# A change to a kernel

A Trainium2 kernel in raw Bass. Each change is traced through the code before it is run; then its result is given, and at the end why.

## The inputs

From the reference program:

~~~python
kernel_name = 'mk_xattn_ffn_d2_seqx_r2_418c9f'
~~~

The reference program's inputs, by name, type and shape:

~~~text
x: float32 [8, 100, 512]
ctx_1024: float32 [8, 722, 512]
L0_xattn_q_w: float32 [512, 512]
L0_xattn_q_b: float32 [512]
L0_xattn_k_w: float32 [512, 512]
L0_xattn_k_b: float32 [512]
L0_xattn_v_w: float32 [512, 512]
L0_xattn_v_b: float32 [512]
L0_xattn_o_w: float32 [512, 512]
L0_xattn_o_b: float32 [512]
L0_ffn_gamma: float32 [512]
L0_ffn_beta: float32 [512]
L0_ffn_Wg: float32 [8, 512]
L0_ffn_bg: float32 [8]
L0_ffn_W1: float32 [8, 2048, 512]
L0_ffn_b1: float32 [8, 2048]
L0_ffn_W2: float32 [8, 512, 2048]
L0_ffn_b2: float32 [8, 512]
L1_xattn_ln_g: float32 [512]
L1_xattn_ln_b: float32 [512]
L1_xattn_Wq: float32 [512, 1024]
L1_xattn_Wkv: float32 [512, 2048]
L1_xattn_Wm: float32 [512, 1024]
L1_xattn_Wo: float32 [1024, 512]
L1_xattn_bo: float32 [512]
L1_ffn_w_router: float32 [8, 512]
L1_ffn_w_gate: float32 [8, 1024, 512]
L1_ffn_w_up: float32 [8, 1024, 512]
L1_ffn_w_down: float32 [8, 512, 1024]
L1_ffn_ln_gamma: float32 [512]
L1_ffn_ln_beta: float32 [512]
~~~

## The kernel

This version passes the check below. Parts that the changes do not touch are left out, as marked.

~~~python
from contextlib import ExitStack
import numpy as np
import concourse.bass as bass
from concourse import mybir
F32 = mybir.dt.float32
F32R = mybir.dt.float32r
I32 = mybir.dt.int32
U32 = mybir.dt.uint32
ALU = mybir.AluOpType
ACT = mybir.ActivationFunctionType
AX = mybir.AxisListType.X
B, T, D, S = 8, 100, 512, 722
# ... lines 13 to 18 left out
H1, HD1 = 16, 64
INNER = H1 * HD1
IC = INNER // 128
KEYS = T + S
MB = [(T + 128 * i, min(128, KEYS - T - 128 * i)) for i in range(-(-S // 128))]
# ... lines 24 to 26 left out
class Steps:
    def __init__(self, eng, sem, first=0):
        self.eng, self.sem, self.first, self.n = eng, sem, first, 0
# ... lines 30 to 32 left out
    def settle(self):
        self.eng.wait_ge(self.sem, self.first + self.n)
# ... lines 35 to 40 left out
        self.ps = ctx.enter_context(nc.psum_tensor("banks", [128, 8, 512], F32))
# ... lines 42 to 51 left out
    def sb(self, ctx, name, shape, dt=F32):
        return ctx.enter_context(self.nc.sbuf_tensor(name, shape, dt))
    def sem(self, name):
        self.sems.append(self.nc.alloc_semaphore(name=name))
        return self.sems[-1]
# ... lines 57 to 60 left out
def after(eng, sem, n):
    if type(n) is not int or n > 0:
        eng.wait_ge(sem, n)
# ... lines 64 to 79 left out
def attention_0(k):
    nc, a, ps = k.nc, k.a, k.ps
    with ExitStack() as c:
# ... lines 83 to 88 left out
        wv, wo = ([k.sb(c, f"a0_{n}_{part}", [128, DC, D], F32R) for part in ("hi", "lo")] for n in ("wv", "wo"))
# ... lines 90 to 98 left out
        yT = [[k.sb(c, f"a0_y{part}{u}", [128, DC, T], F32R) for part in ("hi", "lo")] for u in range(2)]
# ... lines 100 to 114 left out
        made = k.sem("a0_const")
# ... lines 116 to 133 left out
        with nc.Block() as block:
            @block.sync
            def _(sp):
# ... lines 137 to 158 left out
            def _(pool):
                pool.memset(k.ident[:], 0.0).then_inc(made, 1)
                pool.memset(mask[:], 0.0).then_inc(made, 1)
                pool.memset(k.nhalf[:], -0.5).then_inc(made, 1)
                pool.wait_ge(made, 3)
                pool.affine_select(out=k.ident[:], in_=k.ident[:], compare_op=ALU.not_equal, fill=1.0,
                                   base=0, pattern=[[-1, 128]], channel_multiplier=1).then_inc(made, 1)
                pool.affine_select(out=mask[:], in_=mask[:], compare_op=ALU.is_ge, fill=NEG,
                                   base=0, pattern=[[-1, T]], channel_multiplier=1).then_inc(made, 1)
                root(k, pool, rs[:, 0:FIRST], va, ri, 1)
                root(k, pool, rs[:, FIRST:B], va, ri, 2)
                for u in range(2):
                    pool.memset(kD[u][:], 0.0).then_inc(kd_zero, 1)
                pool.memset(zero[:], 0.0).then_inc(zmade, 1)
                pool.wait_ge(zmade, 1)
                for t, n in ((k.rows, PASSES + 1), (k.outs, PASSES)):
                    for r in range(n):
                        pool.dma_start(t[CAP * r:CAP * (r + 1)].rearrange("(p s) d -> p (s d)", p=128),
                                       zero[:]).then_inc(zeroed, 16)
                pool.wait_ge(zeroed, 16 * (2 * PASSES + 1))
            @block.tensor
            def _(pe):
                for n in "t q kk v s y o".split():
                    pe.sem_inc(m[n], AHEAD)
                pe.wait_ge(made, 5)
# ... lines 184 to 197 left out
                def projections(b, u, first=False):
# ... lines 199 to 212 left out
                    pe.wait_ge(m["ys"], done_before(b))
# ... lines 214 to 218 left out
                    mm.then_inc(m["kk"], 1)
                    if first:
# ... lines 221 to 224 left out
                def scores(b, u, part):
                    if part == 0:
                        pe.wait_ge(m["ks"], done(b))
                        pe.wait_ge(m["nm"], b + AHEAD)
                    for g in (2 * part, 2 * part + 1):
                        mm = nc.tensor.matmul(ps[0:T, g, 0:4 * T], qT[u][:, g, :],
                                              kD[u][:, g, :, :].rearrange("p h t -> p (h t)"),
                                              start=True, stop=True)
                    if part == 1:
                        mm.then_inc(m["s"], 1)
# ... lines 235 to 247 left out
                def attended(b, u, last):
                    pe.wait_ge(m["vs"], done(b))
                    if not last:
                        pe.wait_ge(m["ks"], done(b + 1))
                    for g in range(4):
                        pe.wait_ge(pts, 4 * b + g + 3)
                        for h in range(4 * g, 4 * g + 4):
                            mm = nc.tensor.matmul(ps[HD0 * (h % 4):HD0 * (h % 4) + HD0, 4, T * g:T * g + T],
                                                  v[u][:, HD0 * h:HD0 * h + HD0], PT[u][:, h, :],
                                                  start=True, stop=True)
                    mm.then_inc(m["y"], 1)
                def output(b, u, last):
                    pe.wait_ge(m["ys"], done(b))
                    if not last:
                        pe.wait_ge(m["vs"], done(b + 1))
                    pe.wait_ge(wl_done, 2)
                    split_product(yT[u], wo).then_inc(m["o"], 1)
                def head():
                    turn(0, 0, True)
                    projections(0, 0, True)
                    scores(0, 0, 0)
                    scores(0, 0, 1)
                    turn(1, 1)
                def step(n, u, last):
                    projections(n, u)
                    turn_probabilities(n - 1, 1 - u, False)
                    scores(n, u, 0)
                    attended(n - 1, 1 - u, False)
                    scores(n, u, 1)
                    if not last:
                        turn(n + 1, 1 - u)
                    output(n - 1, 1 - u, False)
                def tail(b, u):
                    turn_probabilities(b, u, True)
                    attended(b, u, True)
                    output(b, u, True)
                over_batches(pe.Fori, head, step, tail)
            @block.vector
            def _(dve):
                for n in "xn xT qs ks cl vs nm p ys os".split():
                    dve.sem_inc(m[n], AHEAD)
                stats_own = Steps(dve, own_s)
                for n, some in enumerate((range(FIRST), range(FIRST, B))):
# ... lines 291 to 296 left out
                def normalise_rows(b, u):
                    dve.wait_ge(m["t"], done_before(b))
                    nc.vector.tensor_scalar(xn[u][:], at(k.x, b), at(mv, b)[:, 0:1], rs[:, bass.ds(b, 1)],
# ... lines 300 to 308 left out
                def keys(b, u):
                    dve.wait_ge(m["kk"], done(b))
                    for r in range(4):
                        q = slice(32 * r, 32 * r + 32)
# ... lines 313 to 316 left out
                def values(b, u):
# ... lines 318 to 327 left out
                def attended_low(b, u):
                    dve.wait_ge(m["yh"], done(b))
                    nc.vector.tensor_tensor(yT[u][1][:].rearrange("p c t -> p (c t)"), ps[:, 4, 0:DC * T],
                                            yT[u][0][:].rearrange("p c t -> p (c t)").bitcast(F32), ALU.subtract)\
                        .then_inc(m["ys"], 1)
                def highest(b, u, own, last=False):
                    dve.wait_ge(m["s"], done(b))
                    sc = ps[0:T, 0:4, 0:4 * T].rearrange("p g (h t) -> p g h t", h=4)
                    mk = mask[:].unsqueeze(1).unsqueeze(1).broadcast_to([T, 4, 4, T])
                    dve.wait_ge(m["y"], done_before(b))
                    own.note(nc.vector.tensor_tensor(P[u][:].rearrange("p (g h) t -> p g h t", h=4), sc, mk,
                                                     ALU.add))
                    if not last:
                        rows_turned(b + 1, 1 - u)
                    own.settle()
                    own.link(nc.vector.tensor_reduce(nmax[u][:], P[u][:], AX, ALU.max, negate=True))
                    nc.vector.tensor_scalar(nmax[u][:], nmax[u][:], HD0 ** -0.5, None, ALU.mult)\
                        .then_inc(m["nm"], 1)
                def normalise(b, u, own):
                    dve.wait_ge(m["e"], done(b))
                    own.link(nc.vector.reciprocal(rinv[:], sums[u][:]))
                    nc.vector.tensor_tensor(P[u][:], P[u][:], bc(rinv[:], T), ALU.mult).then_inc(m["p"], 1)
# ... lines 350 to 356 left out
                def head():
# ... lines 358 to 368 left out
                    values(0, 0)
# ... lines 370 to 372 left out
                    highest(0, 0, own)
                    weights_low(2, wo, "o")
                    assert own.n == HEAD
                def step(n, u, last):
                    own = Steps(dve, own_v, HEAD + STEP * (n - 1))
                    queries(n, u)
                    normalise(n - 1, 1 - u, own)
                    keys(n, u)
                    values(n, u)
# ... lines 382 to 385 left out
                    highest(n, u, own, last)
                    add_output(n - 1, own)
                    assert own.n == STEP
                def tail(b, u):
                    own = Steps(dve, own_v, HEAD + STEP * b)
                    normalise(b, u, own)
# ... lines 392 to 394 left out
            @block.scalar
            def _(act):
# ... lines 397 to 407 left out
                def copy_turned(b, u):
# ... lines 409 to 415 left out
                    nc.scalar.copy(yT[u][0][:].rearrange("p c t -> p (c t)"), ps[:, 4, 0:DC * T])\
# ... lines 417 to 420 left out
                def head():
                    context_high(0, 0)
                    context_high(1, 1)
                    for name, part in (("v", wv), ("o", wo)):
# ... lines 425 to 433 left out
def route(k, layer, rows):
    nc, a, ps = k.nc, k.a, k.ps
    L = f"r{layer}_"
    with ExitStack() as c:
# ... lines 438 to 453 left out
        before = k.sb(c, L + "before", [T, B + 1, E])
# ... lines 455 to 460 left out
        made = k.sem(L + "const")
# ... lines 462 to 464 left out
        ex, exd = k.sem(L + "exp_asked"), k.sem(L + "exp_done")
# ... lines 466 to 469 left out
        with nc.Block() as block:
            @block.sync
            def _(sp):
                sp.dma_start(wg[:], a[f"Wg{layer}"].rearrange("(c p) e -> p c e", p=128)).then_inc(w_in, 16)
                if layer == 0:
                    sp.dma_start(gam[:], a["gam0"]).then_inc(w_in, 16)
                    sp.dma_start(bet[:], a["bet0"]).then_inc(w_in, 16)
                    sp.dma_start(bg[:], a["bg0"].partition_broadcast(T)).then_inc(w_in, 16)
            @block.gpsimd
            def _(pool):
                pool.memset(ones[:], 1.0).then_inc(made, 1)
                pool.iota(rev[:], pattern=[[-1, E]], base=E, channel_multiplier=0,
                          allow_small_or_imprecise_dtypes=True).then_inc(made, 1)
                pool.iota(passno[:], pattern=[[1, PASSES + 1], [0, E]], base=0, channel_multiplier=0,
                          allow_small_or_imprecise_dtypes=True).then_inc(made, 1)
                pool.wait_ge(made, 3)
                pool.affine_select(out=upper[:], in_=ones[:], compare_op=ALU.is_gt, fill=0.0,
                                   base=0, pattern=[[1, T]], channel_multiplier=-1).then_inc(made, 1)
# ... lines 488 to 502 left out
            @block.tensor
            def _(pe):
# ... lines 505 to 520 left out
                pe.wait_ge(made, 4)
# ... lines 522 to 524 left out
            @block.vector
            def _(dve):
# ... lines 527 to 555 left out
                dve.wait_ge(made, 4)
                logits = ps[0:T, 4, 0:B * E].rearrange("p (b e) -> p b e", e=E)
                if layer == 0:
                    own.link(nc.vector.tensor_tensor(pr[:], logits, bg[:].unsqueeze(1).broadcast_to([T, B, E]), ALU.add))
                    own.link(nc.vector.tensor_reduce(sm[:], pr[:], AX, ALU.max))
                    nc.vector.tensor_tensor(pr[:], pr[:], bc(sm[:], E), ALU.subtract).then_inc(ex, 1)
# ... lines 562 to 584 left out
                else:
                    nc.vector.tensor_tensor(sm[:], m1[:, 1, :], m1[:, 0, :], ALU.subtract).then_inc(ex, 1)
# ... lines 587 to 613 left out
            @block.scalar
            def _(act):
                if layer == 0:
                    act.wait_ge(w_in, 64)
                for b in range(0, B, 2):
                    act.wait_ge(t_done, b + 1)
                    if layer == 0:
                        for cc in range(DC):
                            ins = nc.scalar.activation(xT[:, b, cc, :], ps[:, b % 4, T * cc:T * cc + T], ACT.Identity,
                                                       bias=bet[:, cc:cc + 1], scale=gam[:, cc:cc + 1])
                    else:
                        ins = nc.scalar.copy(xT[:, b].rearrange("p c t -> p (c t)"), ps[:, b % 4, 0:DC * T])
                    ins.then_inc(x_done[0], 1)
                act.wait_ge(ex, 1)
                if layer == 0:
                    nc.scalar.activation(pr[:], pr[:], ACT.Exp).then_inc(exd, 1)
                else:
                    nc.scalar.activation(sm[:], sm[:], ACT.Exp).then_inc(exd, 1)
def experts(k, layer, rows_in, s1=None):
    nc, a, ps = k.nc, k.a, k.ps
    L = f"e{layer}_"
# ... lines 635 to 644 left out
    with ExitStack() as c:
        raw = [k.sb(c, f"{L}raw{q}", [128, 4, 512]) for q in range(RAW)]
        hi = [[k.sb(c, f"{L}hi{u}_{n}", [128, 4, 512], F32R) for n in range(CH)] for u in range(2)]
        lo = [[k.sb(c, f"{L}lo{u}_{n}", [128, 4, 512], F32R) for n in range(CH)] for u in range(2)]
# ... lines 649 to 677 left out
        with nc.Block() as block:
            @block.sync
            def _(sp):
# ... lines 681 to 685 left out
                def rows(j):
                    sp.wait_ge(t_done, j + 1)
                    sp.dma_start(xs[:], k.rows[bass.ds(j * CAP, CAP), :].rearrange("(s p) d -> p s d", p=128))\
                        .then_inc(x_in, 16)
                def load(j, e, chunks):
                    for g, i in chunks:
                        q = g * CH + i
                        src = a[ups[i] if i < OUT else f"wout{layer}"][bass.ds(e * FG + g, 1)]
                        sp.wait_ge(lo_done, Q * j + q + 1 + Q - RAW)
                        sp.dma_start(raw[q % RAW][:], src.rearrange("o p c f -> (o p) c f")).then_inc(w_in[q], 16)
                def expert(j):
                    return sp.value_load(k.table[0:1, bass.ds(j, 1)], min_val=0, max_val=E - 1)
                first = expert(0)
                load(0, first, FIRST)
                sp.wait_ge(scattered, 16 * 2 * B)
                rows(0)
                load(0, first, LATE)
# ... lines 703 to 707 left out
                if s1 is not None:
                    for n in range(s1.AHEAD):
                        sp.dma_start(s1.ahead(n), s1.chunk(a, n)).then_inc(ahead, 16)
                    sp.dma_start(s1.gam[:], a["ln_g"]).then_inc(ahead, 16)
                    sp.dma_start(s1.bet[:], a["ln_b"]).then_inc(ahead, 16)
                    sp.wait_ge(ahead, 64)
            @block.gpsimd
            def _(pool):
                for b in range(B):
                    for j in range(2):
                        pool.indirect_dma_start(out=k.rows[:, :],
                                                out_offset=bass.IndirectOffsetOnAxis(ap=k.slot[:, j, b:b + 1], axis=0),
                                                in_=rows_in[:, b, :], in_offset=None).then_inc(scattered, 16)
                n = pool.value_load(last, min_val=LEAST, max_val=PASSES)
                pool.sem_inc(y_free, 1)
                with pool.Fori(0, n) as j:
                    pool.wait_ge(y_v, j + 2)
                    pool.wait_ge(y_a, j + 2)
                    pool.dma_start(k.outs[bass.ds(j * CAP, CAP), :].rearrange("(s p) d -> p s d", p=128), y[:])\
                        .then_inc(y_out, 16)
                    pool.wait_ge(y_out, j * 16 + 16)
                    pool.sem_inc(y_free, 1)
            @block.tensor
            def _(pe):
# ... lines 732 to 745 left out
                with pe.Fori(0, n) as j:
                    for kb in range(NB + LAG):
                        if kb < NB:
# ... lines 749 to 752 left out
                            cut = slice(128 * (kb % 4), 128 * (kb % 4) + 128)
                            for i in range(len(ups)):
# ... lines 755 to 759 left out
                                for t, (w, x, cc) in enumerate(terms):
# ... lines 761 to 765 left out
                        if kb >= LAG:
# ... lines 767 to 774 left out
                            for s in range(2):
                                cut = slice(128 * s, 128 * s + 128)
                                for t, (h, w) in enumerate(((hh, wh), (hh, wl), (hl, wh))):
# ... lines 778 to 780 left out
            @block.vector
            def _(dve):
# ... lines 783 to 838 left out
            @block.scalar
            def _(act):
# ... lines 841 to 874 left out
                with act.Fori(0, n) as j:
                    e = 0 if gated else act.value_load(k.table[0:1, bass.ds(j, 1)], min_val=0, max_val=E - 1)
                    for kb in range(NB):
# ... lines 878 to 882 left out
                        else:
                            nc.scalar.activation(hf[kb % 4][:], ps[:, kb % 4, 0:CAP], ACT.Gelu,
                                                 bias=b1[:, bass.ds(e * NB + kb, 1)]).then_inc(f_done, 1)
# ... lines 886 to 895 left out
def combine(k, layer):
    nc, a, ps = k.nc, k.a, k.ps
    L = f"c{layer}_"
    EARLY = B - 2
    with ExitStack() as c:
# ... lines 901 to 916 left out
        with nc.Block() as block:
            @block.sync
            def _(sp):
                if layer == 0:
                    sp.dma_start(y[T:T + E, 1], a["b2"].unsqueeze(1).broadcast_to([E, B, D])).then_inc(c_in, 16)
                else:
                    sp.dma_start(lg[:], a["gam1"].partition_broadcast(T)).then_inc(c_in, 16)
                    sp.dma_start(lb[:], a["bet1"].partition_broadcast(T)).then_inc(c_in, 16)
                    for b in range(B):
                        sp.wait_ge(fin, b + 1)
                        sp.dma_start(a["out"][b], k.x[:, b, :]).then_inc(stored, 16)
                    sp.wait_ge(stored, 16 * B)
            @block.gpsimd
            def _(pool):
                for b in range(B):
                    for j in range(2):
                        pool.indirect_dma_start(out=y[0:T, j, b, :], out_offset=None, in_=k.outs[:, :],
                                                in_offset=bass.IndirectOffsetOnAxis(ap=k.slot[:, j, b:b + 1], axis=0))\
                            .then_inc(y_in[b], 16)
                if layer == 1:
                    root(k, pool, rs[:, 0:EARLY], va, ri, 1)
                    root(k, pool, rs[:, EARLY:B], va, ri, 2)
            @block.tensor
            def _(pe):
                if layer == 0:
                    for b in range(B):
                        pe.wait_ge(dr, b + 1)
                        mm = nc.tensor.transpose(ps[0:T + E, b // 4, T * (b % 4):T * (b % 4) + T], dg[:, 1, b, :],
                                                 k.ident[0:T, 0:T])
                    mm.then_inc(wt, 1)
                    pe.wait_ge(wc, 1)
                    pe.wait_ge(c_in, 16)
                for b in range(B):
                    pe.wait_ge(dr, b + 1)
                    pe.wait_ge(y_in[b], 32)
                    nc.tensor.matmul(ps[0:T, b, :], dg[:, 0, b, 0:T], y[0:T, 0, b, :], start=True, stop=False)
                    second = (dT[:, b, :], y[:, 1, b, :]) if layer == 0 else (dg[:, 1, b, 0:T], y[0:T, 1, b, :])
                    nc.tensor.matmul(ps[0:T, b, :], *second, start=False, stop=True).then_inc(added, 1)
            @block.vector
            def _(dve):
# ... lines 957 to 978 left out
                else:
# ... lines 980 to 982 left out
                    for part in (slice(0, EARLY), slice(EARLY, B)):
# ... lines 984 to 996 left out
class Attention1:
    AHEAD = 2
    def __init__(self, k, ctx):
        nc = k.nc
        self.q = nc.dram_tensor("own_q", (2, B, 128, IC, T), F32, kind="Internal").ap()
        self.kk = nc.dram_tensor("own_k", (2, B, 128, IC, T), F32, kind="Internal").ap()
        self.v = nc.dram_tensor("own_v", (B, T, INNER), F32, kind="Internal").ap()
        self.wo = k.sb(ctx, "a1_wo", [128, IC, D])
# ... lines 1005 to 1009 left out
    def ahead(self, n):
        return self.wo[:, 4 * n:4 * n + 4, :]
    @staticmethod
    def chunk(a, n):
        w, first = [(a["Wq"], 0), (a["Wkv"], 0), (a["Wkv"], INNER), (a["Wm"], 0)][n // 2]
        first += 512 * (n % 2)
        return w[:, first:first + 512].rearrange("(c p) n -> p c n", p=128)
def project(k, s1):
    nc, a, ps = k.nc, k.a, k.ps
    N = 4 * T
    with ExitStack() as c:
        CHUNKS = 8
        later = [k.sb(c, f"p_raw{n}", [128, DC, 512]) for n in range(4)]
        raw = [s1.ahead(n) if n < s1.AHEAD else later[n % 4][:] for n in range(CHUNKS)]
# ... lines 1024 to 1032 left out
        scale = (HD1 ** -0.5, 1.0)
# ... lines 1034 to 1048 left out
        with nc.Block() as block:
            @block.sync
            def _(sp):
                sp.sem_inc(st_free, 2)
                for n in range(s1.AHEAD, CHUNKS):
                    if n >= s1.AHEAD + 4:
                        sp.wait_ge(lo_done, n - 3)
                    sp.dma_start(raw[n], s1.chunk(a, n)).then_inc(w_in[n], 16)
                for nb in range(3):
                    sp.dma_start(s1.craw[nb][:], a["ctxT"][0].rearrange("(c p) s -> p c s", p=128)
                                 [:, :, 128 * nb:128 * nb + 128]).then_inc(ctx_in, 16)
                sp.wait_ge(ctx_in, 48)
            @block.gpsimd
            def _(pool):
                root(k, pool, rs[:], va, ri, 1)
                for t, n in ((s1.q, 0), (s1.kk, 1)):
# ... lines 1065 to 1074 left out
                for n in range(2):
                    for b in range(B):
                        u = b % 2
                        pool.wait_ge(v_st[u], 4 * n + b // 2 + 1)
                        pool.dma_start(s1.v[b][:, 512 * n:512 * n + 512], vst[u][:]).then_inc(v_out[u], 16)
                for u in range(2):
                    pool.wait_ge(v_out[u], 16 * B)
            @block.tensor
            def _(pe):
# ... lines 1084 to 1095 left out
                for t in range(2):
                    for i in range(2):
                        pe.wait_ge(lo_done, 2 * t + i + 1)
                        for half in range(2):
                            if t == 0 and i == 0:
                                pe.wait_ge(xl_r, 4 * half + 4)
                            for m in range(4):
# ... lines 1103 to 1106 left out
                                for n, (w, x, cc) in enumerate(terms):
# ... lines 1108 to 1113 left out
                for n in range(2):
                    pe.wait_ge(lo_done, 4 + n + 1)
                    for b in range(B):
# ... lines 1117 to 1122 left out
                        for q, (x, w, cc) in enumerate(terms):
# ... lines 1124 to 1134 left out
            @block.vector
            def _(dve):
# ... lines 1137 to 1152 left out
                def rows_scaled(b):
                    dve.wait_ge(t_done, b + 1)
                    for cc in range(DC // 2, DC):
                        ins = nc.vector.tensor_scalar(xf[:, cc, T * b:T * b + T], ps[:, row_bank(b, cc), T * cc:T * cc + T],
                                                      s1.gam[:, cc:cc + 1], s1.bet[:, cc:cc + 1], ALU.mult, ALU.add)
# ... lines 1158 to 1187 left out
                low_of(6, s1.wm[1][:, :, 0:512], s1.wm[0][:, :, 0:512])
                run(0)
                low_of(7, s1.wm[1][:, :, 512:1024], s1.wm[0][:, :, 512:1024])
                run(1)
            @block.scalar
            def _(act):
                nc.scalar.copy(hi[0][:], raw[0]).then_inc(hi_done, 1)
                for b in range(B):
                    act.wait_ge(t_done, b + 1)
                    for cc in range(DC // 2):
                        ins = nc.scalar.activation(xf[:, cc, T * b:T * b + T], ps[:, row_bank(b, cc), T * cc:T * cc + T],
                                                   ACT.Identity, bias=s1.bet[:, cc:cc + 1], scale=s1.gam[:, cc:cc + 1])
# ... lines 1200 to 1203 left out
                def high(n, dst):
                    if n >= s1.AHEAD:
# ... lines 1206 to 1226 left out
                high(6, s1.wm[0][:, :, 0:512])
                run(0)
                high(7, s1.wm[0][:, :, 512:1024])
                run(1)
def attend(k, s1):
    nc, a, ps = k.nc, k.a, k.ps
    NB = len(MB)
    NV = 2 * NB
    ORDER = [(0, 0), (1, 0), (0, 1), (1, 1)] + [(nb, g) for nb in range(2, NB) for g in range(2)]
    FINAL = [max(n for n in range(NV) if ORDER[n][0] == nb) for nb in range(NB)]
    MIDDLE = {0: 0, 1: 2, 2: 3, 3: 5, 4: 7, 5: 9, 6: 10, 7: 11}
    END = {0: 1, 2: 4, 3: 6, 4: 8}
    SPLIT = {0: (1, 2), 1: (1, 3), 2: (1, 4), 3: (1, 5), 6: (2, 0), 7: (2, 1)}
    WIDE = [(0, 512), (512, KEYS - 512)]
    SLOTS = 4
    assert KEYS - 512 >= 256 and len(MIDDLE) + len(END) == NV
    with ExitStack() as c:
# ... lines 1244 to 1250 stand in the diff
        PT = [k.sb(c, f"a1_PT{u}", [128, len(KB1), T]) for u in range(4)]
        yT = k.sb(c, "a1_yT", [128, IC, T])
        bo = k.sb(c, "a1_bo", [T, D])
# ... lines 1254 to 1260 stand in the diff
        v_in = [k.sem(f"a1_v_in{u}") for u in range(2)]
        val, val_v, val_a = k.sem("a1_values"), k.sem("a1_values_dve"), k.sem("a1_values_act")
        tk, th, tl = k.sem("a1_keys_turned"), k.sem("a1_keys_hi"), k.sem("a1_keys_lo")
        sc, nm, ex = k.sem("a1_scores"), k.sem("a1_max"), k.sem("a1_exp")
        ri, pn, pt = k.sem("a1_rinv"), k.sem("a1_prob"), k.sem("a1_prob_turned")
        pt_v, pt_a = k.sem("a1_probT_dve"), k.sem("a1_probT_act")
        yd, ys = k.sem("a1_y"), k.sem("a1_yT_ready")
        o_in = k.sem("a1_o_in")
        od, os_, own_v = k.sem("a1_o"), k.sem("a1_added"), k.sem("a1_dve_own")
        def two_banks(n):
            return ps[:, n:n + 2, :].rearrange("p a n -> p (a n)")
        def over_steps(eng, step):
            def body(b, u, left):
                for m in range(2, IC):
                    step(b, u, m, left)
                for m in range(2):
                    step(b + 1, 1 - u, m, left - 1 if left < 2 else 2 if type(b) is not int else B - 2 - b)
# ... lines 1278 to 1284 left out
        def exists(p):
            return type(p) is not int or 0 <= p < B * IC
        with nc.Block() as block:
            @block.sync
            def _(sp):
                def context(b, nb):
                    b, nb = b + nb // NB, nb % NB
                    if type(b) is int and b >= B:
                        return
                    first, size = MB[nb][0] - T, MB[nb][1]
                    after(sp, cl_done, NB * b + nb - 2)
                    src = a["ctxT"][bass.ds(b, 1)].rearrange("b (c p) s -> p (b c) s", p=128)
                    sp.dma_start(craw[nb % 3][:, :, 0:size], src[:, :, first:first + size])\
                        .then_inc(craw_in[nb % 3], 16)
                def own(b, m):
                    b, m = b + m // IC, m % IC
# ... lines 1301 to 1312 stand in the diff
                def own_values(b, u):
                    after(sp, yd, IC * (b - 1))
                    sp.dma_start(v[u][0:T, 0, :], s1.v[bass.ds(b, 1)].rearrange("b t n -> t (b n)"))\
# ... lines 1316 to 1322 stand in the diff
                own_values(1, 1)
                sp.dma_start(s1.wo[:], a["Wo"].rearrange("(c p) n -> p c n", p=128)).then_inc(o_in, 16)
                sp.dma_start(bo[:], a["bo"].partition_broadcast(T)).then_inc(o_in, 16)
                for nb in range(3, NB + 4):
                    context(0, nb)
                def step(b, u, m, left):
                    if left >= 0:
                        own(b, m + SLOTS - 1)
                    if m in SPLIT and left >= SPLIT[m][0]:
                        context(b + SPLIT[m][0], SPLIT[m][1] + 2)
# ... lines 1333 to 1342 stand in the diff
                    nb, g = ORDER[n]
                    size = MB[nb][1]
                    pe.wait_ge(cl_done, NB * b + nb + 1)
                    terms = [(x, w, cc) for cc in range(DC) for x, w in
                             ((ch[nb % 3], s1.wm[0]), (ch[nb % 3], s1.wm[1]), (cl[nb % 3], s1.wm[0]))]
                    for t, (x, w, cc) in enumerate(terms):
                        mm = nc.tensor.matmul(ps[0:size, bank, :], x[:, cc, 0:size],
# ... lines 1350 to 1352 left out
                def values_copied(b, n):
                    pe.wait_ge(val_v if n % 2 else val_a, NB * b + n // 2 + 1)
                def values_ahead(b, n):
                    if n == 0:
                        values_copied(b, NV - 1)
                    else:
                        values_copied(b + 1, n - 1)
                    if n == FINAL[0] + 1:
                        pe.wait_ge(os_, b + 1)
                    values(b + 1, n, 6)
                def keys(p, m, u):
                    after(pe, pt_v, 2 * p - 4)
                    after(pe, pt_a, 2 * p - 4)
                    for nb, (first, size) in enumerate(MB):
                        o = 128 * nb
# ... lines 1368 to 1380 stand in the diff
                    pe.wait_ge(pn, h + 1)
                    after(pe, pt_v, h)
                    after(pe, pt_a, h)
                    for n, (first, size) in enumerate(KB1):
                        mm = nc.tensor.transpose(ps[0:size, 4 + n // 5, T * (n % 5):T * (n % 5) + T],
                                                 P[(2 * m + two) % 4][:, first:first + size], k.ident[0:T, 0:T])
                    mm.then_inc(pt, 1)
                def attended(p, m, u):
                    pe.wait_ge(pt_v, 2 * p + 2)
                    pe.wait_ge(pt_a, 2 * p + 2)
                    pe.wait_ge(ys, p - 1 + 2)
                    for n, (first, size) in enumerate(KB1):
                        for two in range(2):
                            h = 2 * m + two
                            mm = nc.tensor.matmul(ps[64 * two:64 * two + 64, 7, 128 * (m % 2):128 * (m % 2) + T],
                                                  v[u][0:size, n, HD1 * h:HD1 * h + HD1], PT[h % 4][0:size, n, :],
                                                  start=n == 0, stop=n == len(KB1) - 1)
                    mm.then_inc(yd, 1)
# ... lines 1399 to 1407 stand in the diff
                            values_copied(b + 1, NV - 2)
                            keys(p + 1, 0, 1 - u)
                        else:
# ... lines 1411 to 1429 stand in the diff
                        values_ahead(b, END[m])
                    if m == 1 and exists(p - 2):
                        pe.wait_ge(ys, IC * b + 2)
                        if left >= 1:
                            values_copied(b + 1, MIDDLE[1])
                        elif type(b) is int:
                            pe.wait_ge(os_, b)
                        for j in range(IC):
                            mm = nc.tensor.matmul(ps[0:T, 6, :], yT[:, j, :], s1.wo[:, j, :],
                                                  start=j == 0, stop=j == IC - 1)
                        mm.then_inc(od, 1)
                for n in range(NV):
                    if n >= 4:
                        values_copied(0, n - 4)
                    values(0, n, n % 4)
                values_copied(0, NV - 2)
                values_copied(0, NV - 1)
                keys(0, 0, 0)
                pe.wait_ge(o_in, 32)
                over_steps(pe, step)
            def copy_values(eng, copy, done, b, u, n, bank):
# ... lines 1451 to 1454 left out
            def begin(split, evacuate):
                for nb in range(3):
                    split(0, nb)
                for n in range(NV):
                    evacuate(0, 0, n, n % 4)
                    if n in FINAL and FINAL.index(n) + 3 < NB + 2:
                        split(0, FINAL.index(n) + 3)
            @block.vector
            def _(dve):
                dve.sem_inc(os_, 1)
# ... lines 1465 to 1470 left out
                def evacuate(b, u, n, bank):
                    if n % 2 == 1:
                        copy_values(dve, nc.vector.tensor_copy, val_v, b, u, n, bank)
                def keys(p, m):
                    s = m % SLOTS
                    dve.wait_ge(th, p + 1)
                    nc.vector.tensor_tensor(kT[s][:, 1, T:KEYS], two_banks(4)[:, 0:S],
# ... lines 1478 to 1484 stand in the diff
                    h = 2 * m + two
                    dve.wait_ge(ex, 2 * p + two + 1)
                    nc.vector.reciprocal(rinv[:, h:h + 1], sums[:, h:h + 1]).then_inc(ri, 1)
                    dve.wait_ge(ri, 2 * p + two + 1)
                    nc.vector.tensor_scalar(P[h % 4][:], P[h % 4][:], rinv[:, h:h + 1], None, ALU.mult)\
                        .then_inc(pn, 1)
                def turned(p, m, two):
                    dve.wait_ge(pt, 2 * p + two + 1)
                    nc.vector.tensor_copy(PT[(2 * m + two) % 4][:, 5:7, :].rearrange("p n t -> p (n t)"),
                                          ps[:, 5, 0:2 * T]).then_inc(pt_v, 1)
                def step(b, u, m, left):
# ... lines 1496 to 1514 stand in the diff
                    if m in SPLIT and left >= SPLIT[m][0]:
                        split(b + SPLIT[m][0], SPLIT[m][1])
                    if m == 1 and exists(p - 2):
                        xb = at(k.x, b - 1)
                        dve.wait_ge(od, b)
                        nc.vector.tensor_tensor(xb, xb, ps[0:T, 6, :], ALU.add).then_inc(own_v, 1)
                        dve.wait_ge(own_v, b)
                        nc.vector.tensor_tensor(xb, xb, bo[:], ALU.add).then_inc(os_, 1)
                        dve.wait_ge(os_, b + 1)
                        nc.vector.bn_stats(at(k.st, b - 1), xb)
                begin(split, evacuate)
                keys(0, 0)
                over_steps(dve, step)
            @block.scalar
            def _(act):
                act.sem_inc(ys, 2)
                def split(b, nb):
# ... lines 1532 to 1535 left out
                    after(act, val, NV * pb + FINAL[pn_] + 1)
                    nc.scalar.copy(ch[nb % 3][:, :, 0:size], craw[nb % 3][:, :, 0:size]).then_inc(ch_done, 1)
                def evacuate(b, u, n, bank):
                    if n % 2 == 0:
                        copy_values(act, nc.scalar.copy, val_a, b, u, n, bank)
                def keys(p, m):
                    act.wait_ge(tk, p + 1)
                    nc.scalar.copy(kT[m % SLOTS][:, 0, T:KEYS], two_banks(4)[:, 0:S]).then_inc(th, 1)
                def exponent(p, m, two):
                    h = 2 * m + two
                    act.wait_ge(nm, 2 * p + two + 1)
                    nc.scalar.activation(P[h % 4][:], two_banks(2 * two)[0:T, 0:KEYS], ACT.Exp, bias=nmax[:, h:h + 1],
                                         accum_out=sums[:, h:h + 1]).then_inc(ex, 1)
                def turned(p, m, two):
                    act.wait_ge(pt, 2 * p + two + 1)
                    nc.scalar.copy(PT[(2 * m + two) % 4][:, 0:5, :].rearrange("p n t -> p (n t)"), ps[:, 4, 0:5 * T])\
                        .then_inc(pt_a, 1)
                def attended(p, m):
                    act.wait_ge(yd, p + 1)
                    nc.scalar.copy(yT[:, m, :], ps[:, 7, 128 * (m % 2):128 * (m % 2) + T]).then_inc(ys, 1)
                def step(b, u, m, left):
                    p = IC * b + m
                    if left >= (1 if m == IC - 1 else 0):
# ... lines 1559 to 1573 stand in the diff
                        split(b + SPLIT[m][0], SPLIT[m][1])
                begin(split, evacuate)
                keys(0, 0)
                over_steps(act, step)
def build(nc, a):
    with ExitStack() as ctx:
        k = Core(nc, ctx, a)
        def routed(layer, s1=None):
            with ExitStack() as c:
# ... lines 1583 to 1585 left out
                experts(k, layer, rows, s1)
# ... lines 1587 to 1589 left out
        with ExitStack() as shared:
            s1 = Attention1(k, shared)
            routed(0, s1)
            combine(k, 0)
            k.end_stage()
            s1.context_weights(k, shared)
            for stage in (project, attend):
                stage(k, s1)
# ... lines 1598 to 1633 left out
~~~

## The check

Each version is built for the chip and then run in the instruction-level simulator with its race detector on. The run must end, and the outputs must be finite and agree with the reference within bounds. A version can fail by a data race, a semaphore race, a deadlock, NaN or inf, wrong values, a read of memory that it has not written, or a refusal by the build. The simulator fills memory that was never written with NaN and refuses most reads of bytes that still belong to an earlier tile.

## Change 1, to the kernel above

~~~diff
--- before.py
+++ after.py
@@ -1244,7 +1244,7 @@
         craw = s1.craw
         ch = [k.sb(c, f"a1_ch{u}", [128, DC, 128], F32R) for u in range(3)]
         cl = [k.sb(c, f"a1_cl{u}", [128, DC, 128], F32R) for u in range(3)]
-        qD = [k.sb(c, f"a1_qD{u}", [128, 2, 2, T], F32R) for u in range(SLOTS)]
+        q = [k.sb(c, f"a1_q{u}", [128, 2, T], F32R) for u in range(SLOTS)]
         kT = [k.sb(c, f"a1_kT{u}", [128, 2, KEYS], F32R) for u in range(SLOTS)]
         v = [k.sb(c, f"a1_v{u}", [128, len(KB1), INNER]) for u in range(2)]
         P = [k.sb(c, f"a1_P{u}", [T, KEYS]) for u in range(4)]
@@ -1254,7 +1254,6 @@
         nmax = k.sb(c, "a1_nmax", [T, H1])
         sums = k.sb(c, "a1_sums", [T, H1])
         rinv = k.sb(c, "a1_rinv", [T, H1])
-        made = k.sem("a1_const")
         craw_in = [k.sem(f"a1_craw_in{u}") for u in range(3)]
         ch_done, cl_done = k.sem("a1_ch_done"), k.sem("a1_cl_done")
         qk_in = [k.sem(f"a1_qk_in{u}") for u in range(SLOTS)]
@@ -1301,12 +1300,10 @@
                     if not exists(IC * b + m):
                         return
                     s = m % SLOTS
-                    after(sp, sc, 2 * (IC * b + m - SLOTS + 1))
-                    for two in range(2):
-                        r = slice(64 * two, 64 * two + 64)
-                        sp.dma_start(qD[s][r, :, two, :].bitcast(F32),
-                                     s1.q[:, bass.ds(b, 1), r, m, :].rearrange("n b p t -> p (n b) t"))\
-                            .then_inc(qk_in[s], 16)
+                    after(sp, sc, IC * b + m - SLOTS + 1)
+                    sp.dma_start(q[s][:].bitcast(F32),
+                                 s1.q[:, bass.ds(b, 1), :, m, :].rearrange("n b p t -> p (n b) t"))\
+                        .then_inc(qk_in[s], 16)
                     sp.dma_start(kT[s][:, :, 0:T].bitcast(F32),
                                  s1.kk[:, bass.ds(b, 1), :, m, :].rearrange("n b p t -> p (n b) t"))\
                         .then_inc(qk_in[s], 16)
@@ -1316,7 +1313,6 @@
                         .then_inc(v_in[u], 16)
                 for u in range(3):
                     sp.sem_inc(craw_in[u], 16)
-                sp.wait_ge(made, SLOTS)
                 for m in range(SLOTS - 1):
                     own(0, m)
                 own_values(0, 0)
@@ -1333,10 +1329,6 @@
                     if m == 1 and left >= 1 and not (type(b) is int and b == 0):
                         own_values(b + 1, 1 - u)
                 over_steps(sp, step)
-            @block.gpsimd
-            def _(pool):
-                for s in range(SLOTS):
-                    pool.memset(qD[s][:].bitcast(U32), 0).then_inc(made, 1)
             @block.tensor
             def _(pe):
                 def values(b, n, bank):
@@ -1368,13 +1360,15 @@
                         mm = nc.tensor.transpose(ps[:, 4 + o // 512, o % 512:o % 512 + size],
                                                  v[u][0:size, 1 + nb, 128 * m:128 * m + 128], k.ident[0:size, 0:size])
                     mm.then_inc(tk, 1)
-                def scores(p, m, two):
+                def scores(p, m):
                     s = m % SLOTS
-                    after(pe, ex, 2 * p + two - 1)
+                    after(pe, ex, 2 * p)
                     for f, (first, wide) in enumerate(WIDE):
-                        for t, (q, kk) in enumerate(((0, 0), (0, 1), (1, 0))):
-                            mm = nc.tensor.matmul(ps[0:T, 2 * two + f, 0:wide], qD[s][:, q, two, :],
-                                                  kT[s][:, kk, first:first + wide], start=t == 0, stop=t == 2)
+                        for t, (qn, kk) in enumerate(((0, 0), (0, 1), (1, 0))):
+                            for two in range(2):
+                                r = slice(HD1 * two, HD1 * two + HD1)
+                                mm = nc.tensor.matmul(ps[0:T, 2 * two + f, 0:wide], q[s][r, qn, :],
+                                                      kT[s][r, kk, first:first + wide], start=t == 0, stop=t == 2)
                     mm.then_inc(sc, 1)
                 def turn(p, m, two):
                     h = 2 * p + two
@@ -1399,9 +1393,9 @@
                 def step(b, u, m, left):
                     p = IC * b + m
                     if left >= 0:
-                        pe.wait_ge(qk_in[m % SLOTS], 48 * (2 * b + m // SLOTS + 1))
+                        pe.wait_ge(qk_in[m % SLOTS], 32 * (2 * b + m // SLOTS + 1))
                         pe.wait_ge(tl, p + 1)
-                        scores(p, m, 0)
+                        scores(p, m)
                     ahead = left >= (1 if m == IC - 1 else 0)
                     if ahead:
                         if m == IC - 1:
@@ -1411,19 +1405,17 @@
                             if m + 1 == IC // 2:
                                 values_copied(b, NV - 1)
                             keys(p + 1, m + 1, u)
-                    if exists(p - 2):
-                        ub = u if m >= 2 else 1 - u
-                        if m == 2:
-                            pe.wait_ge(v_in[u], 8 * (b - u) + 16)
-                        attended(p - 2, (m - 2) % IC, ub)
                     if left >= 1 and m in MIDDLE:
                         values_ahead(b, MIDDLE[m])
                     if exists(p - 1):
                         if ahead:
                             pe.wait_ge(tl, p + 2)
                         turn(p - 1, (m - 1) % IC, 0)
-                    if left >= 0:
-                        scores(p, m, 1)
+                    if exists(p - 2):
+                        ub = u if m >= 2 else 1 - u
+                        if m == 2:
+                            pe.wait_ge(v_in[u], 8 * (b - u) + 16)
+                        attended(p - 2, (m - 2) % IC, ub)
                     if exists(p - 1):
                         turn(p - 1, (m - 1) % IC, 1)
                     if left >= 1 and m in END:
@@ -1478,7 +1470,7 @@
                                             kT[s][:, 0, T:KEYS].bitcast(F32), ALU.subtract).then_inc(tl, 1)
                 def highest(p, m, two):
                     h = 2 * m + two
-                    dve.wait_ge(sc, 2 * p + two + 1)
+                    dve.wait_ge(sc, p + 1)
                     nc.vector.tensor_reduce(nmax[:, h:h + 1], two_banks(2 * two)[0:T, 0:KEYS], AX, ALU.max, negate=True)\
                         .then_inc(nm, 1)
                 def normalise(p, m, two):
@@ -1496,19 +1488,16 @@
                     p = IC * b + m
                     if left >= 0:
                         highest(p, m, 0)
+                        highest(p, m, 1)
                     if left >= (1 if m == IC - 1 else 0):
                         keys(p + 1, (m + 1) % IC)
-                    if exists(p - 1):
-                        normalise(p - 1, (m - 1) % IC, 1)
                     if left >= 0:
                         normalise(p, m, 0)
+                        normalise(p, m, 1)
                     if left >= 1 and m in MIDDLE:
                         evacuate(b + 1, 1 - u, MIDDLE[m], 6)
                     if exists(p - 1):
                         turned(p - 1, (m - 1) % IC, 0)
-                    if left >= 0:
-                        highest(p, m, 1)
-                    if exists(p - 1):
                         turned(p - 1, (m - 1) % IC, 1)
                     if left >= 1 and m in END:
                         evacuate(b + 1, 1 - u, END[m], 6)
@@ -1559,15 +1548,15 @@
                         keys(p + 1, (m + 1) % IC)
                     if left >= 0:
                         exponent(p, m, 0)
-                    if exists(p - 2):
-                        attended(p - 2, (m - 2) % IC)
+                        exponent(p, m, 1)
                     if left >= 1 and m in MIDDLE:
                         evacuate(b + 1, 1 - u, MIDDLE[m], 6)
                     if exists(p - 1):
                         turned(p - 1, (m - 1) % IC, 0)
+                    if exists(p - 2):
+                        attended(p - 2, (m - 2) % IC)
+                    if exists(p - 1):
                         turned(p - 1, (m - 1) % IC, 1)
-                    if left >= 0:
-                        exponent(p, m, 1)
                     if left >= 1 and m in END:
                         evacuate(b + 1, 1 - u, END[m], 6)
                     if m in SPLIT and left >= SPLIT[m][0]:
~~~

### Trace

1. Hunks in order.
 - Allocation: `qD` [128,2,2,T] becomes `q` [128,2,T], four slots.
 - Semaphore `made` goes.
 - SP `own`: two half DMAs become one, and the `sc` threshold changes.
 - The SP wait on `made` and the pool memsets go.
 - PE `scores(p, m)` now does both heads, with 64-row operands, on banks 0-3. It waits `ex` 2p and increments `sc` once.
 - PE step: the `qk_in` factor is 32, and `attended(p - 2)` moves behind `values_ahead(b, MIDDLE[m])` and `turn(.., 0)`.
 - DVE: `highest` waits `sc` p+1, and both highest and both normalise calls run early.
 - ACT: both exponents run early, and `attended` moves behind `turned(.., 0)`.

2. Is all of `q` written before it is read? The source `s1.q[:, b, :, m, :]` has shape 2,1,128,T and rearranges to [128,2,T], the whole slot. No zero padding is needed, because the stationary is now `q[s][r, qn, :]` with r = 0:64 or 64:128, matched by `kT[s][r, ...]`. The products dropped were all against zeros, so the value is unchanged. `made` had one waiter, SP, and it is removed too. The remaining printed lines of `attend` do not name it.

3. Does `qk_in` count right? Each slot use posts 16+16. At b=0, m=0 the wait is 32; at m=4 it is 64; at b=1, m=0 it is 96. With IC=8 and SLOTS=4 there are two uses per batch, so the counts agree. Reuse: `own` for index x waits `sc` x-3, which is the end of scores(x-4), the slot's last reader. For x=4 that is 1. One use's DMAs are in flight per semaphore at a time, since PE waited for the full count before scores(x-4).

4. Are the 64-row matmuls legal, and do they collide? Starts 0 and 64 are tile positions that the Trainium skill's TensorE page allows. Its PSUM page forbids two row tiles writing one bank at once. Row tile 0 writes banks 0 and 1, row tile 64 writes banks 2 and 3, so no bank is shared. The accumulation groups lie in different banks, so `start=t == 0` on one does not clear another. Widths are 512 and 822-512=310, each within a bank. The last matmul carries `sc`, and matmuls complete in program order.

5. Banks 0-3 between steps: scores(p) waits `ex` 2p. exponent(p-1,1) is the 2p-th increment, and each exponent follows its `nm`, hence the reduce. While ACT reads banks 0-1 for head 0, DVE may reduce banks 2-3, which are different banks. At p=0, `after` with 0 skips the wait and banks 0-3 were released by `values_copied(0, NV - 2)` and `values_copied(0, NV - 1)`.

6. `P[h % 4]`: exponent(p) overwrites the pair of p-2. It follows `nm`, then `sc` p+1, then scores(p), which PE issues after turn(p-2,1) of step p-1. Ordered.
 `PT`: turned(p-1) overwrites the pair of p-3. It waits on turn(p-1,..), issued in step p after attended(p-3) of step p-1. attended(p-2) reads the other pair. The move does no harm here.

7. Banks 4/5: keys(p+1) waits `pt_v` and `pt_a` 2p-2, the end of turned(p-2,1). turn(p-1,0) waits `tl` p+2. turn(p-1,1) waits 2p-1 on both. All held.
 Bank 7: does PE attended(p-2) meet ACT's copy of attended(p-3)? `ys` p-1 covers only p-4. But `pt_a` 2p-2 needs ACT turned(p-2,1), which in ACT's new step p-1 still follows attended(p-3). Ordered by the strict FIFO and that semaphore.

8. Deadlock? In step p PE does scores, keys, middle values, turn 0, attended, turn 1. DVE does highest twice, keys, normalise twice, evacuate, turned twice. ACT does keys, exponent twice, evacuate, turned 0, attended, turned 1. ACT attended waits `yd` p-1, which PE issues before it needs turned(p-1,1). PE turn 1 needs `pt_a` 2p-1, given before ACT attended. Last trips: p=64 runs turn(63) with `pn` 127 and 128, both supplied at p=63. At p=65 attended(63) gives `ys` 66 = 8*8+2. No cycle appears.

9. The moved `attended` reads `v[ub]`. Could the middle evacuation now overwrite that buffer? Take b=1, u=1, m=1, so p=9. PE calls attended(7, 7, ub) with ub = 1-u = 0, reading `v[0][0:size, n, HD1*h:...]` for h=14,15: columns 896-1023, all blocks. Batch 2 also goes to v[0]: `evacuate(b + 1, 1 - u, MIDDLE[m], 6)`. MIDDLE[1]=2, and `ORDER[2]` is (0, 1): key block 0, column half g=1, that is columns 512-1023 of block 1. The two overlap in block n=1, columns 896-1023.

10. What orders that pair? Before the change, PE issued attended(7) and then `values_ahead(b, 2)`, so the `val` increment that released ACT's copy lay behind the reads. Now PE issues values for n=2 first, then waits `tl`, runs turn(8,0), and only then attended(7). n=2 is even, so ACT copies it, after exponent(9,0) and (9,1) and before turned(8,0) and its own attended. None of those earlier ACT waits (`tk` 10+1, `nm` 19 and 20) depends on PE attended(7), since all come from PE work issued before it.

11. Could the body of `copy_values` wait on `yd`? Lines 1451 to 1454 are left out, as is the exact destination slice. The arguments (b, u, n, bank) and the reads in `keys` (`v[u][0:size, 1 + nb, ...]`) fix the buffer as v[0] and the block as 1+nb. No printed line shows a `yd` wait for ACT before the copy.

12. Do the other middle trips close? m=0: n=0 is (0,0), columns 0-511, while attended(8b-2) reads heads 12 and 13, columns 768-895. Disjoint. END[0]=1 is (1,0), disjoint from head 14 and 15 reads as well. END[1]=4 comes after attended in PE order. From m=2 on, attended reads v[u], not the buffer being filled. Only m=1 is exposed, on each batch with b >= 1 and left >= 1.

13. Weighing: operand shapes, counts, banks and liveness hold. The one fault is the write of v[1-u] block 1, columns 512-1023, by ACT against PE's read in attended(8b-1). The copy is released by `val` before that read is issued, and nothing printed makes it wait. It would also put batch b+1 values into batch b-1's head 14 and 15 sums, but the unordered access pair comes first. The forecast is a data race at step b=1, m=1, with the unseen body of `copy_values` as the only reserve.

Verdict before the run: it fails with a data race (chance of passing: 6 in 100).

### Result

The version failed with a data race.

~~~text
RaceCondition: Single-core race (core 0)
WRITE(a1_v0) without proper synchronization with prior op READ(a1_v0) which is PE instruction #4572, but this WRITE is only synchronized with PE instructions through #4562.
Prior Instruction I-5506 :  PE Matmult out=[dt.float32@banks_set+3712:[[4096, 64], [1, 100]]] in=[dt.float32@a1_PT2_set+100:[[700, 128], [1, 100]], dt.float32@a1_v0_set+1920:[[7168, 128], [1, 64]]] start_tensor_calc=False stop_tensor_calc=False tile_size=(128, 64) tile_position=(0, 0) 
Current Instruction I-8662 : ACT TensorCopy wait:S[a1_values]>=R[Activation_tmp_8659] out=[dt.float32@a1_v0_set+1536:[[7168, 128], [1, 512]]] in=[dt.float32@banks_set+3072:[[4096, 128], [1, 512]]]  update:S[a1_values_act]++1
~~~

## Trying a fix

Step 10 found this fault. PE's read at `a1_v0` +1920 is 1024+896: block 1, head 14, in `attended` m=7. ACT's write at +1536 is block 1, columns 512-1023, copied from bank 6. Its `a1_values` wait reaches PE only through #4562, before read #4572.

~~~diff
--- before.py
+++ after.py
@@ -1406,4 +1406,9 @@
                                 values_copied(b, NV - 1)
                             keys(p + 1, m + 1, u)
+                    if exists(p - 2):
+                        ub = u if m >= 2 else 1 - u
+                        if m == 2:
+                            pe.wait_ge(v_in[u], 8 * (b - u) + 16)
+                        attended(p - 2, (m - 2) % IC, ub)
                     if left >= 1 and m in MIDDLE:
                         values_ahead(b, MIDDLE[m])
@@ -1412,10 +1417,4 @@
                             pe.wait_ge(tl, p + 2)
                         turn(p - 1, (m - 1) % IC, 0)
-                    if exists(p - 2):
-                        ub = u if m >= 2 else 1 - u
-                        if m == 2:
-                            pe.wait_ge(v_in[u], 8 * (b - u) + 16)
-                        attended(p - 2, (m - 2) % IC, ub)
-                    if exists(p - 1):
                         turn(p - 1, (m - 1) % IC, 1)
                     if left >= 1 and m in END:
~~~

With `attended(p - 2)` issued before `values_ahead(b, MIDDLE[m])`, the `val` increment that releases ACT's copy follows the reads of v[1-u]. Its waits, `pt_v` and `pt_a` 2p-2 and `ys` p-1, are supplied by step p-1, and `pt_a` also covers ACT's bank 7 copy of p-3, so no cycle is added. The merged scores, the 64-row operands and the DVE and ACT orders stay. The remaining risk is a later fault that the first race hid. Chance of passing: 88 in 100.

The patched version passed the check.

The pass confirms the cure: the `a1_values` increment that releases the refill again follows the reads. The patch gives up the change's later place for PE's `attended` at each m, although step 12 finds only m=1 exposed. The rest of the change stays, with ACT's `attended` still behind `evacuate`, so PE's order alone protects the buffer there. No other printed place shows the slip. The patched version was not run on a chip.

## Why change 1 failed

The deciding rule: a wait on a matmul's increment covers PE's matmuls up to the one that carries it, and none that PE issues later. The Trainium skill's PSUM page adds that matmuls complete in program order. Before change 1 two things protected these lines: PE issued `attended` first, and ACT's own `attended`, with its `yd` wait, came before `evacuate`. A chip could be harmed too: nothing stops ACT replacing values that PE has yet to read.

The trace in hindsight. Steps 9 and 10 decided it, and they hold. One detail in step 12 is false: `END` has no entry for 1, and the 4 is `END[2]`. It changes nothing, because at m=2 `attended` reads `v[u]` and not the buffer being filled. Step 11 rested on the left-out body of `copy_values`; the message settles that doubt, showing only a wait on `a1_values` and the assumed destination. The message does not print b; buffer v0 fits the traced b=1. The bank, slot and liveness arguments in steps 4 to 8 are not contradicted by the patched version, which keeps the merged scores, but for the chip they are not run. The trace named no second fault.

To carry over. When a consumer's matmuls move behind the matmuls whose semaphore releases a refill, check every step where both use the same buffer, above all at the batch boundary where the last steps of the old batch still read it. Check also whether the refilling engine's own wait on the consumer moved behind the refill.
